# A change to a kernel

A Trainium2 kernel in Tile for eight cores. Each change is traced through the code before it is run; then its result is given, and at the end why.

## The inputs

From the reference program:

~~~python
kernel_name = 'mk_seq_postln_d2_jaxref_r8_374d21'
~~~

The reference program's inputs, by name, type and shape, before any split over the cores:

~~~text
L0_attn_x: bfloat16 [32, 256, 128]
L0_attn_W_qkv: bfloat16 [384, 128]
L0_attn_b_qkv: bfloat16 [384]
L0_attn_W_out: bfloat16 [128, 128]
L0_attn_b_out: bfloat16 [128]
L0_ffn_gate_w: bfloat16 [8, 128]
L0_ffn_w1: bfloat16 [8, 128, 128]
L0_ffn_b1: bfloat16 [8, 128]
L0_ffn_w2: bfloat16 [8, 128, 128]
L0_ffn_b2: bfloat16 [8, 128]
L0_ffn_w3: bfloat16 [8, 128, 128]
L0_ffn_b3: bfloat16 [8, 128]
L0_ffn_sw1: bfloat16 [128, 128]
L0_ffn_sb1: bfloat16 [128]
L0_ffn_sw2: bfloat16 [128, 128]
L0_ffn_sb2: bfloat16 [128]
L0_ffn_sw3: bfloat16 [128, 128]
L0_ffn_sb3: bfloat16 [128]
L1_attn_w_qkv: bfloat16 [128, 384]
L1_attn_b_qkv: bfloat16 [384]
L1_attn_w_out: bfloat16 [128, 128]
L1_attn_b_out: bfloat16 [128]
L1_attn_w_gate: bfloat16 [128, 128]
L1_attn_b_gate: bfloat16 [128]
L1_attn_pos_bias: bfloat16 [44, 16]
L1_ffn_gate_w: bfloat16 [8, 128]
L1_ffn_expert_w: bfloat16 [8, 128, 128]
~~~

## The kernel

This version passes the check below.

~~~python
import numpy as np
import ml_dtypes
import concourse.bass as bass
import concourse.tile as tile
from concourse import mybir
F32 = mybir.dt.float32
BF = mybir.dt.bfloat16
OP = mybir.AluOpType
ACTF = mybir.ActivationFunctionType
AX = mybir.AxisListType
EPS = 1e-5
SLOTS = [4, 3, 2, 1, 0, 8, 6, 16, 12, 32, 24, 64, 48, 128, 96, 192]
PAD = 192
def input_shard_spec():
    return {"L0_attn_x": (("core_a", "core_b", "hbm"), None, None)}
def _bf(a):
    return np.asarray(a, np.float32).astype(ml_dtypes.bfloat16)
def _host_consts():
    h = np.arange(16)
    slopes = 2.0 ** (-h / 2.0)
    i = np.arange(128)
    T = np.exp(-slopes[None, :, None] * np.abs(i[:, None, None] - i[None, None, :]))
    ident = np.eye(128)
    bones = np.zeros((128, 16))
    bones[np.arange(128), np.arange(128) // 8] = 1.0
    sel = np.zeros((128, 8, 128))
    for e in range(8):
        sel[e, e, :] = 1.0
    n = np.arange(256)
    lo, hi = n < 128, n >= 128
    pat = np.stack([np.where(hi, n - 128, 0), np.where(hi, 1, 0), np.where(lo, 128 - n, 0), np.where(lo, 1, 0)]).astype(np.float64)
    augq = np.zeros((4, 32, 256))
    augq[:, 8:12] = pat
    augq[:, 12:16] = pat
    augk = np.zeros((4, 4, 32, 256))
    r8 = np.sqrt(8.0)
    for g in range(4):
        for j in range(4):
            s = slopes[4 * g + j] * r8
            v = np.stack([np.where(lo, -s, 0), np.where(lo, -s * (128 - n), 0), np.where(hi, -s, 0), np.where(hi, -s * (n - 128), 0)])
            vh = _bf(v).astype(np.float64)
            vl = v - vh
            augk[g, j, 8:12] = vh
            augk[g, j, 12:16] = vl
    augq = augq.reshape(128, 256)
    augk = augk.transpose(1, 2, 0, 3).reshape(128, 1024)
    c = np.concatenate([ident, bones, sel.reshape(128, 1024), augq, augk], axis=1)
    return _bf(c), _bf(T.reshape(128, 2048)), np.eye(128, dtype=np.float32)
C_ID, C_BO, C_SEL, C_AQ, C_AK, C_END = 0, 128, 144, 1168, 1424, 2448
def kernel(tc, ins, outs):
    nc = tc.nc
    out = outs[0]
    hc, hT, hI = _host_consts()
    d_c = nc.inline_tensor(hc, name="kc_consts")
    d_T = nc.inline_tensor(hT, name="kc_alibi")
    d_I = nc.inline_tensor(hI, name="kc_ident")
    V, S, P, G = nc.vector, nc.scalar, nc.tensor, nc.gpsimd
    from contextlib import ExitStack
    st = ExitStack()
    with st:
        cp = st.enter_context(tc.sbuf_pool(name="const", bufs=1))
        wp = st.enter_context(tc.sbuf_pool(name="work", bufs=2))
        ps = st.enter_context(tc.psum_pool(name="ps", bufs=1))
        dp = st.enter_context(tc.tile_pool(name="dr", bufs=1, space=bass.MemoryType.DRAM))
        st.enter_context(tc.manual_schedule(engines={mybir.EngineType.Activation}))
        BUFS = {"mm": 2, "s2": 2, "o": 1, "y": 1}
        def bank(tag, shape, dt=F32):
            return ps.tile(shape, dt, tag=tag, bufs=BUFS[tag], name=tag)
        stA = cp.tile([128, 128], BF, name="stA")
        stB = cp.tile([128, 128], BF, name="stB")
        wqe = cp.tile([128, 2, 4, 4, 32], BF, name="wqe")
        V.memset(stA[:], 0.0)
        G.memset(wqe[:], 0.0)
        V.memset(stB[:], 0.0)
        x_sb = cp.tile([128, 8, 128], BF, name="x_sb")
        xv = ins["L0_attn_x"].rearrange("b (t p) c -> p (b t) c", p=128)
        cc_t = cp.tile([128, C_END], BF, name="cc_t")
        wq_sb = cp.tile([128, 3, 128], BF, name="wq_sb")
        bqkv = ins["L0_attn_b_qkv"]
        b1qkv = ins["L1_attn_b_qkv"]
        LD = nc.sync.dma_start
        LD(out=wq_sb[:], in_=ins["L0_attn_W_qkv"].rearrange("(k p) i -> p k i", p=128))
        S.dma_start(out=cc_t[:, 0:C_SEL], in_=d_c[:, 0:C_SEL])
        LD(out=x_sb[:, 0:4, :], in_=xv[:, 0:4, :])
        LD(out=stA[4:12, :].rearrange("g (j r) -> g j r", j=4)[:, :, 0:8], in_=bqkv[0:256].rearrange("(g j d) -> g j d", g=8, j=4))
        LD(out=stA[0:1, :], in_=ins["L0_attn_b_out"][:].unsqueeze(0))
        LD(out=stA[1:2, :], in_=bqkv[256:384].unsqueeze(0))
        S.dma_start(out=cc_t[:, C_AQ:C_END], in_=d_c[:, C_AQ:C_END])
        LD(out=cc_t[:, C_SEL:C_AQ], in_=d_c[:, C_SEL:C_AQ])
        T_sb = cp.tile([128, 16, 128], BF, name="T_sb")
        LD(out=T_sb[:, 0:4], in_=d_T[:, 0:512].rearrange("p (h n) -> p h n", h=4))
        LD(out=T_sb[:, 4:16], in_=d_T[:, 512:2048].rearrange("p (h n) -> p h n", h=12))
        LD(out=x_sb[:, 4:8, :], in_=xv[:, 4:8, :])
        wo_sb = cp.tile([128, 128], BF, name="wo_sb")
        LD(out=wo_sb[:], in_=ins["L0_attn_W_out"][:, :])
        LD(out=stA[2:3, :], in_=ins["L1_attn_b_out"][:].unsqueeze(0))
        LD(out=stA[3:4, :].rearrange("o (d h) -> o d h", d=8), in_=b1qkv[256:384].rearrange("(h d) -> d h", h=16).unsqueeze(0), allow_slow_non_contiguous=True)
        for nm, r, k in [("L0_ffn_b1", 0, 8), ("L0_ffn_sb1", 8, 1), ("L0_ffn_b3", 9, 8), ("L0_ffn_sb3", 17, 1), ("L0_ffn_gate_w", 18, 8), ("L1_ffn_gate_w", 26, 8)]:
            LD(out=stB[r:r + k, :], in_=ins[nm][:].unsqueeze(0) if k == 1 else ins[nm][:, :])
        LD(out=stB[34:36, :], in_=b1qkv[0:256].rearrange("(k c) -> k c", k=2))
        LD(out=stB[36:37, :].rearrange("o (d h) -> o d h", d=8), in_=ins["L1_attn_b_gate"][:].rearrange("(h d) -> d h", h=16).unsqueeze(0), allow_slow_non_contiguous=True)
        idf = cp.tile([128, 128], F32, name="idf")
        LD(out=idf[:], in_=d_I[:, :])
        w1_sb = cp.tile([128, 9, 128], BF, name="w1_sb")
        w3_sb = cp.tile([128, 9, 128], BF, name="w3_sb")
        w2_sb = cp.tile([128, 9, 128], BF, name="w2_sb")
        b2a = cp.tile([128, 128], BF, name="b2a")
        G.memset(b2a[:], 0.0)
        for t, a, b in ((w1_sb, "L0_ffn_w1", "L0_ffn_sw1"), (w3_sb, "L0_ffn_w3", "L0_ffn_sw3"), (w2_sb, "L0_ffn_w2", "L0_ffn_sw2")):
            LD(out=t[:, 8, :], in_=ins[b][:, :])
            LD(out=t[:, 0:8, :], in_=ins[a].rearrange("e d i -> d e i"))
        LD(out=b2a[0:8, :], in_=ins["L0_ffn_b2"][:, :])
        LD(out=b2a[8:9, :], in_=ins["L0_ffn_sb2"][:].unsqueeze(0))
        pbb = cp.tile([128, 44, 16], BF, name="pbb")
        LD(out=pbb[:].rearrange("p a h -> p (a h)"), in_=ins["L1_attn_pos_bias"].rearrange("a h -> (a h)").partition_broadcast(128))
        wqkv1 = cp.tile([128, 384], BF, name="wqkv1")
        LD(out=wqkv1[:], in_=ins["L1_attn_w_qkv"][:, :])
        wg1 = cp.tile([128, 128], BF, name="wg1")
        LD(out=wg1[:], in_=ins["L1_attn_w_gate"][:, :])
        wo1 = cp.tile([128, 128], BF, name="wo1")
        wov = ins["L1_attn_w_out"].rearrange("(h d) o -> d h o", h=16)
        for d in range(8):
            LD(out=wo1[16 * d:16 * d + 16, :], in_=wov[d])
        ew_sb = cp.tile([128, 8, 128], BF, name="ew_sb")
        LD(out=ew_sb[:], in_=ins["L1_ffn_expert_w"].rearrange("e d c -> d e c"))
        vpad = dp.tile([4, PAD + 256, 128], BF, name="vpad")
        cdr = dp.tile([2, 8, 512], BF, name="cdr")
        zt = cp.tile([96, 256], BF, name="zt")
        G.memset(zt[:], 0.0)
        for b in range(4):
            LD(out=vpad[b, 0:PAD, :].rearrange("(p r) c -> p (r c)", p=96), in_=zt[:])
        mhalf = cp.tile([128, 4], F32, name="mhalf")
        G.memset(mhalf[:], -0.5)
        ident = cc_t[:, C_ID:C_ID + 128]
        bones = cc_t[:, C_BO:C_BO + 16]
        augq = cc_t[:, C_AQ:C_AQ + 256]
        augk = cc_t[:, C_AK:C_AK + 1024].rearrange("p (g n) -> p g n", g=4)
        sel = cc_t[:, C_SEL:C_SEL + 1024].rearrange("p (e m) -> p e m", e=8)
        wvT = cp.tile([128, 128], BF, name="wvT")
        pw = bank("mm", [128, 3, 128], BF)
        for k in range(3):
            P.transpose(pw[:, k, :], wq_sb[:, k, :], ident)
        for k in range(2):
            V.tensor_copy(out=wqe[:, k, :, :, 0:8], in_=pw[:, k, :].rearrange("p (g j d) -> p g j d", g=4, j=4))
        S.copy(wvT[:], pw[:, 2, :])
        xT = cp.tile([128, 1024], BF, name="xT")
        def load_xT(hf):
            px = bank("mm", [128, 4, 128], BF)
            for t in range(4):
                P.transpose(px[:, t, :], x_sb[:, 4 * hf + t, :], ident)
            V.tensor_copy(out=xT[:, hf * 512:(hf + 1) * 512], in_=px[:].rearrange("p t c -> p (t c)"))
        load_xT(0)
        pst = bank("mm", [128, 128], BF)
        P.transpose(pst[:], stA[:], ident)
        colA = cp.tile([128, 16], F32, name="colA")
        S.copy(colA[:], pst[:, 0:16])
        def bias_mm(dst, row, start, stop=False, lo=0, hi=128):
            P.matmul(dst, lhsT=sel[:, row, :], rhs=stA[:, lo:hi], start=start, stop=stop, skip_group_check=True)
        colB = cp.tile([128, 40], F32, name="colB")
        bgh = cp.tile([128, 1], F32, name="bgh")
        woT = cp.tile([128, 128], BF, name="woT")
        def late_prep():
            p2 = bank("mm", [128, 128], BF)
            P.transpose(p2[:], stB[:], ident)
            V.tensor_copy(out=colB[:], in_=p2[:, 0:40])
            V.tensor_scalar(out=bgh[:], in0=colB[:, 36:37], scalar1=0.5, scalar2=None, op0=OP.mult)
            p3 = bank("mm", [128, 128], BF)
            P.transpose(p3[:], wo_sb[:], ident)
            V.tensor_copy(out=woT[:], in_=p3[:])
        q_e = cp.tile([128, 4, 4, 256], BF, name="q_e")
        k_e = cp.tile([128, 4, 4, 256], BF, name="k_e")
        va = cp.tile([128, 8, 16, 9], BF, name="va")
        G.memset(va[:, :, :, 8:9], 1.0)
        def proj_v(hf):
            t = 4 * hf
            pv = bank("mm", [128, 4, 128])
            for u in range(4):
                P.matmul(pv[:, u, :], lhsT=xT[:, (t + u) * 128:(t + u + 1) * 128], rhs=wvT[:], start=True, stop=False, skip_group_check=True)
                bias_mm(pv[:, u, :], 1, False, True)
            V.tensor_copy(out=va[:, t:t + 4, :, 0:8], in_=pv[:].rearrange("p t (h d) -> p t h d", h=16))
        def proj_qk(hf, g):
            for k, dst in ((0, q_e), (1, k_e)):
                pq = bank("mm", [128, 512])
                P.matmul(pq[:], lhsT=wqe[:, k, g, :, :].rearrange("p j r -> p (j r)"), rhs=xT[:, hf * 512:(hf + 1) * 512], start=True, stop=True)
                aug = augq if k == 0 else augk[:, g, :]
                V.scalar_tensor_tensor(
                    out=dst[:, g, 2 * hf:2 * hf + 2, :], in0=pq[:].rearrange("p (b n) -> p b n", b=2),
                    scalar=colA[:, 4 + 4 * k + g:5 + 4 * k + g], in1=aug.unsqueeze(1).to_broadcast([128, 2, 256]),
                    op0=OP.add, op1=OP.add)
        x1 = cp.tile([128, 8, 128], F32, name="x1")
        def layer_norm(z, dst, nt, eng):
            stt = wp.tile([128, nt, 6], F32, tag="bnst", name="bnst")
            mv = wp.tile([128, nt, 2], F32, tag="bnmv", name="bnmv")
            for t in range(nt):
                V.bn_stats(out=stt[:, t, :], in_=z[:, t, :])
            for t in range(nt):
                V.bn_aggr(out=mv[:, t, :], in_=stt[:, t, :])
            rs = wp.tile([128, nt], F32, tag="rs", name="rs")
            G.tensor_scalar(out=rs[:], in0=mv[:, :, 1], scalar1=EPS, scalar2=None, op0=OP.add)
            G.tensor_tensor(out=rs[:], in0=rs[:], in1=mhalf[:, 0:nt], op=OP.pow)
            if eng == "V":
                for t in range(nt):
                    V.tensor_scalar(out=dst[:, t, :], in0=z[:, t, :], scalar1=mv[:, t, 0:1], scalar2=rs[:, t:t + 1], op0=OP.subtract, op1=OP.mult)
            else:
                nm = wp.tile([128, nt], F32, tag="nm", name="nm")
                V.scalar_tensor_tensor(out=nm[:], in0=mv[:, :, 0], scalar=-1.0, in1=rs[:], op0=OP.mult, op1=OP.mult)
                for t in range(nt):
                    if eng == "S" or (eng == "SG" and t % 2 == 0):
                        S.activation(out=dst[:, t, :], in_=z[:, t, :], func=ACTF.Identity, scale=rs[:, t:t + 1], bias=nm[:, t:t + 1])
                    else:
                        G.tensor_scalar(out=dst[:, t, :], in0=z[:, t, :], scalar1=rs[:, t:t + 1], scalar2=nm[:, t:t + 1], op0=OP.mult, op1=OP.add)
        o_cur = [None]
        def attn0(b, g, pool_t=False):
            if g == 0:
                o_cur[0] = bank("o", [128, 2, 16, 9])
            o = o_cur[0]
            for pr in range(2):
                p = wp.tile([128, 2, 2, 2, 128], BF, tag="p", bufs=4, name="p")
                s = bank("s2", [128, 2, 2, 2, 128])
                for mb in range(2):
                    for k in range(2):
                        nb = mb if k == 0 else 1 - mb
                        for jj in range(2):
                            j = 2 * pr + jj
                            r = slice(32 * j, 32 * j + 16)
                            P.matmul(s[:, jj, mb, k, :], lhsT=k_e[r, g, b, mb * 128:(mb + 1) * 128], rhs=q_e[r, g, b, nb * 128:(nb + 1) * 128], start=True, stop=True, tile_position=(32 * j, 0))
                S.activation(out=p[:], in_=s[:], func=ACTF.Exp, scale=float(8 ** -0.5))
                h = 4 * g + 2 * pr
                eng = G if (pool_t and pr == 1) else V
                eng.tensor_tensor(out=p[:, :, :, 0, :], in0=p[:, :, :, 0, :], in1=T_sb[:, h:h + 2, :].unsqueeze(2).to_broadcast([128, 2, 2, 128]), op=OP.mult)
                for jj in range(2):
                    for nb in range(2):
                        for mb in range(2):
                            P.matmul(o[:, nb, h + jj, :], lhsT=p[:, jj, mb, 0 if mb == nb else 1, :], rhs=va[:, 2 * b + mb, h + jj, :], start=(mb == 0), stop=(mb == 1))
        def attn0_fin(b):
            o = o_cur[0]
            r = wp.tile([128, 2, 16], F32, tag="rec", name="rec")
            V.reciprocal(out=r[:], in_=o[:, :, :, 8])
            at = wp.tile([128, 2, 16, 8], BF, tag="at", name="at")
            V.tensor_tensor(out=at[:], in0=o[:, :, :, 0:8], in1=r[:].unsqueeze(3).to_broadcast([128, 2, 16, 8]), op=OP.mult)
            pt = bank("mm", [128, 2, 128], BF)
            for t in range(2):
                P.transpose(pt[:, t, :], at[:, t].rearrange("p h d -> p (h d)"), ident)
            aT = wp.tile([128, 2, 128], BF, tag="aT", name="aT")
            V.tensor_copy(out=aT[:], in_=pt[:])
            py = bank("mm", [128, 2, 128])
            for t in range(2):
                P.matmul(py[:, t, :], lhsT=aT[:, t, :], rhs=woT[:], start=True, stop=False, skip_group_check=True)
                bias_mm(py[:, t, :], 0, False)
                P.matmul(py[:, t, :], lhsT=ident, rhs=x_sb[:, 2 * b + t, :], start=False, stop=True, skip_group_check=True)
            layer_norm(py[:], x1[:, 2 * b:2 * b + 2, :], 2, "V")
        gT = [colB[:, 18:26], colB[:, 26:34]]
        cTs = [[cp.tile([128 if l == 0 else 8, 512], BF, name=f"cT{l}{h}") for h in range(2)] for l in range(2)]
        def prep_cT():
            for h in range(2):
                G.memset(cTs[0][h][:], 0.0)
                G.memset(cTs[0][h][0:9, :], 1.0)
        def xpose32(src, nm):
            px = bank("mm", [128, 4, 128])
            for t in range(4):
                P.transpose(px[:, t, :], src[:, t, :], idf[:])
            t32 = wp.tile([128, 512], F32, tag="t32", bufs=1, name="t32")
            S.copy(t32[:], px[:].rearrange("p t c -> p (t c)"))
            tb = wp.tile([128, 512], BF, tag=nm, name=nm)
            V.tensor_copy(out=tb[:], in_=t32[:])
            return t32, tb
        def router(l, hf, t32):
            pl = bank("mm", [128, 4, 8])
            for t in range(4):
                P.matmul(pl[:, t, :], lhsT=t32[:, t * 128:(t + 1) * 128], rhs=gT[l], start=True, stop=True)
            lg = wp.tile([128, 4, 8], F32, tag="lg", name="lg")
            V.tensor_copy(out=lg[:], in_=pl[:])
            m8 = wp.tile([128, 4, 8], F32, tag="m8", name="m8")
            for t in range(4):
                V.max(out=m8[:, t, :], in_=lg[:, t, :])
            ex = wp.tile([128, 4, 8], F32, tag="ex", name="ex")
            V.tensor_tensor(out=ex[:], in0=lg[:], in1=m8[:, :, 0:1].to_broadcast([128, 4, 8]), op=OP.subtract)
            S.activation(out=ex[:], in_=ex[:], func=ACTF.Exp)
            mk = wp.tile([128, 4, 8], F32, tag="mk", name="mk")
            V.tensor_tensor(out=mk[:], in0=lg[:], in1=m8[:, :, 1:2].to_broadcast([128, 4, 8]), op=OP.is_ge)
            em = wp.tile([128, 4, 8], F32, tag="em", name="em")
            V.tensor_tensor(out=em[:], in0=ex[:], in1=mk[:], op=OP.mult)
            sm = wp.tile([128, 4], F32, tag="sm", name="sm")
            V.tensor_reduce(out=sm[:], in_=(ex if l == 0 else em)[:], axis=AX.X, op=OP.add)
            V.reciprocal(out=sm[:], in_=sm[:])
            c = wp.tile([128, 4, 8], BF, tag="c", name="c")
            V.tensor_tensor(out=c[:], in0=em[:], in1=sm[:].unsqueeze(2).to_broadcast([128, 4, 8]), op=OP.mult)
            pc = bank("mm", [8, 4, 128], BF)
            for t in range(4):
                P.transpose(pc[:, t, :], c[:, t, :], ident)
            cT = cTs[l][hf]
            V.tensor_copy(out=cT[0:8, :], in_=pc[:].rearrange("p t c -> p (t c)"))
            cB = wp.tile([128, 8, 512], BF, tag="cB", bufs=2, name="cB")
            if l == 0:
                nc.sync.dma_start(out=cdr[hf, :, :], in_=cT[0:8, :])
                nc.sync.dma_start(out=cB[:], in_=cdr[hf].partition_broadcast(128))
            else:
                for q in range(4):
                    pb = bank("s2", [128, 2, 512])
                    for u in range(2):
                        P.matmul(pb[:, u, :], lhsT=sel[0:8, 2 * q + u, :], rhs=cT[0:8, :], start=True, stop=True)
                    S.copy(cB[:, 2 * q:2 * q + 2, :], pb[:])
            return cT, cB
        x2 = cp.tile([128, 8, 128], F32, name="x2")
        F0 = [None, None]
        def ffn0_pre(hf):
            t32, xb1 = xpose32(x1[:, 4 * hf:4 * hf + 4, :], "xb1")
            F0[hf] = (xb1,) + router(0, hf, t32)
        def ffn0(hf, npool=2):
            xb1, cT, cB = F0[hf]
            y = bank("y", [128, 4, 128])
            for t in range(4):
                P.matmul(y[:, t, :], lhsT=cT[:, t * 128:(t + 1) * 128], rhs=b2a[:], start=(t == 0), stop=False, skip_group_check=True)
            order = [8] + list(range(8))
            for i, e in enumerate(order):
                h1 = bank("mm", [128, 512])
                P.matmul(h1[:], lhsT=w1_sb[:, e, :], rhs=xb1[:], start=True, stop=True)
                sl = wp.tile([128, 512], BF, tag="sl", bufs=4, name="sl")
                S.activation(out=sl[:], in_=h1[:], func=ACTF.Silu, bias=colB[:, e:e + 1])
                h3 = bank("mm", [128, 512])
                P.matmul(h3[:], lhsT=w3_sb[:, e, :], rhs=xb1[:], start=True, stop=True)
                gg = wp.tile([128, 512], BF, tag="gg", bufs=4, name="gg")
                V.scalar_tensor_tensor(out=gg[:], in0=h3[:], scalar=colB[:, 9 + e:10 + e], in1=sl[:], op0=OP.add, op1=OP.mult)
                if e < 8:
                    (G if i % 3 == 1 else V).tensor_tensor(out=gg[:], in0=gg[:], in1=cB[:, e, :], op=OP.mult)
                for t in range(4):
                    P.matmul(y[:, t, :], lhsT=gg[:, t * 128:(t + 1) * 128], rhs=w2_sb[:, e, :], start=False, stop=(i == 8), skip_group_check=True)
            z = wp.tile([128, 4, 128], F32, tag="z", bufs=1, name="z")
            V.tensor_tensor(out=z[:], in0=y[:], in1=x1[:, 4 * hf:4 * hf + 4, :], op=OP.add)
            layer_norm(z[:], x2[:, 4 * hf:4 * hf + 4, :], 4, "SG")
        Mb = cp.tile([128, 17, 16], BF, name="Mb")
        Wb = cp.tile([128, 17, 16], BF, name="Wb")
        wgp = cp.tile([128, 8, 16], BF, name="wgp")
        wvp = cp.tile([128, 8, 16], BF, name="wvp")
        wo1h = cp.tile([128, 128], BF, name="wo1h")
        ewT = cp.tile([128, 8, 128], BF, name="ewT")
        def l1_prep():
            G.tensor_copy(out=wgp[:], in_=wg1[:].rearrange("p (h d) -> p d h", h=16))
            G.tensor_copy(out=wvp[:], in_=wqkv1[:, 256:384].rearrange("p (h d) -> p d h", h=16))
            G.tensor_scalar(out=wo1h[:], in0=wo1[:], scalar1=0.5, scalar2=None, op0=OP.mult)
            for q in range(2):
                pe = bank("mm", [128, 4, 128], BF)
                for e in range(4):
                    P.transpose(pe[:, e, :], ew_sb[:, 4 * q + e, :], ident)
                S.copy(ewT[:, 4 * q:4 * q + 4, :], pe[:])
            pv_, tmp = pbb[:], cp.tile([128, 17, 16], F32, name="ptmp")
            wf = cp.tile([128, 17, 16], F32, name="wf")
            df = cp.tile([128, 44, 16], F32, name="df")
            one = [(slice(3, 4), slice(1, 2)), (slice(1, 2), slice(3, 4)), (slice(6, 15, 2), slice(7, 24, 4)), (slice(15, 16), slice(27, 28))]
            two = [(slice(2, 3), slice(5, 6), slice(2, 3)), (slice(0, 1), slice(9, 10), slice(6, 7)), (slice(5, 14, 2), slice(13, 30, 4), slice(10, 27, 4))]
            zt2 = cp.tile([128, 2, 16], F32, name="zt2")
            def far(a):
                return a[:, 32:44, :].rearrange("p (j u) h -> p h j u", u=4)[:, :, :, 1:4]
            def fold(src, dst, op):
                for s_, t_ in one:
                    G.tensor_copy(out=dst[:, s_, :], in_=src[:, t_, :])
                for s_, t_, u_ in two:
                    V.tensor_tensor(out=dst[:, s_, :], in0=src[:, t_, :], in1=src[:, u_, :], op=op)
                V.tensor_reduce(out=dst[:, 4, :], in_=src.rearrange("p (j u) h -> p h j u", u=4)[:, :, :, 0], axis=AX.X, op=op)
                V.tensor_reduce(out=zt2[:, 0, :], in_=far(src), axis=AX.XY, op=op)
                V.tensor_reduce(out=zt2[:, 1, :], in_=src[:, 30:32, :].rearrange("p i h -> p h i"), axis=AX.X, op=op)
                V.tensor_tensor(out=dst[:, 16, :], in0=zt2[:, 0, :], in1=zt2[:, 1, :], op=op)
            fold(pv_, tmp[:], OP.max)
            G.memset(df[:], 0.0)
            for s_, t_, u_ in two:
                for w_ in (t_, u_):
                    G.tensor_tensor(out=df[:, w_, :], in0=pv_[:, w_, :], in1=tmp[:, s_, :], op=OP.subtract)
            G.tensor_tensor(out=df[:, 0:41:4, :], in0=pv_[:, 0:41:4, :], in1=tmp[:, 4:5, :].to_broadcast([128, 11, 16]), op=OP.subtract)
            G.tensor_tensor(out=df[:, 30:32, :], in0=pv_[:, 30:32, :], in1=tmp[:, 16:17, :].to_broadcast([128, 2, 16]), op=OP.subtract)
            for j in range(3):
                sl3 = slice(33 + 4 * j, 36 + 4 * j)
                G.tensor_tensor(out=df[:, sl3, :], in0=pv_[:, sl3, :], in1=tmp[:, 16:17, :].to_broadcast([128, 3, 16]), op=OP.subtract)
            S.activation(out=df[:], in_=df[:], func=ACTF.Exp)
            fold(df[:], wf[:], OP.add)
            G.tensor_copy(out=Mb[:], in_=tmp[:])
            G.tensor_copy(out=Wb[:], in_=wf[:])
        x3 = cp.tile([128, 8, 128], F32, name="x3")
        kp = [cp.tile([128, 2, PAD + 256], BF, name=f"kp{i}") for i in range(2)]
        for i in range(2):
            G.memset(kp[i][:, :, 0:PAD], 0.0)
        A1 = [None, None]
        def attn1_pre(hf):
            px = bank("mm", [128, 4, 128])
            for t in range(4):
                P.transpose(px[:, t, :], x2[:, 4 * hf + t, :], idf[:])
            x2T = wp.tile([128, 512], BF, tag="x2T", name="x2T")
            S.copy(x2T[:], px[:].rearrange("p t c -> p (t c)"))
            pv = bank("mm", [128, 4, 128])
            for t in range(4):
                P.matmul(pv[:, t, :], lhsT=x2T[:, t * 128:(t + 1) * 128], rhs=wvp[:].rearrange("p d h -> p (d h)"), start=True, stop=False, skip_group_check=True)
                bias_mm(pv[:, t, :], 3, False, True)
            v1 = wp.tile([128, 4, 128], BF, tag="v1", name="v1")
            S.copy(v1[:], pv[:])
            vs = [wp.tile([128, 16, 128], BF, tag="vs", bufs=6, name="vs") for _ in range(4)]
            for i in range(2):
                b = 2 * hf + i
                nc.sync.dma_start(out=vpad[b, PAD:PAD + 256, :].rearrange("(t p) c -> p t c", p=128), in_=v1[:, 2 * i:2 * i + 2, :])
            for i in range(2):
                b = 2 * hf + i
                for t in range(2):
                    r0 = PAD + t * 128
                    nc.sync.dma_start(out=vs[2 * i + t][:, 0:5, :], in_=bass.AP(tensor=vpad[:].tensor, offset=vpad[b, r0 - 4, :].offset, ap=[[128, 128], [1, 640]]))
                    for sl_ in range(5, 15, 2):
                        a_, b_ = SLOTS[sl_], SLOTS[sl_ + 1]
                        src = bass.AP(tensor=vpad[:].tensor, offset=vpad[b, r0 - a_, :].offset, ap=[[128, 128], [(a_ - b_) * 128, 2], [1, 128]])
                        nc.sync.dma_start(out=vs[2 * i + t][:, sl_:sl_ + 2, :], in_=src)
                    nc.sync.dma_start(out=vs[2 * i + t][:, 15, :], in_=vpad[b, r0 - 192:r0 - 64, :])
            pq = bank("mm", [128, 512])
            P.matmul(pq[:], lhsT=wqkv1[:, 0:128], rhs=x2T[:], start=True, stop=True)
            q1 = wp.tile([128, 2, 256], BF, tag="q1", name="q1")
            V.tensor_scalar(out=q1[:].rearrange("p b n -> p (b n)"), in0=pq[:], scalar1=colB[:, 34:35], scalar2=float(8 ** -0.5), op0=OP.add, op1=OP.mult)
            pk = bank("mm", [128, 512])
            P.matmul(pk[:], lhsT=wqkv1[:, 128:256], rhs=x2T[:], start=True, stop=True)
            S.activation(out=kp[hf][:, :, PAD:], in_=pk[:].rearrange("p (b n) -> p b n", b=2), func=ACTF.Identity, bias=colB[:, 35:36])
            pg = bank("mm", [128, 512])
            P.matmul(pg[:], lhsT=wgp[:].rearrange("p d h -> p (d h)"), rhs=x2T[:], start=True, stop=True)
            tg = wp.tile([128, 512], BF, tag="tg", name="tg")
            S.activation(out=tg[:], in_=pg[:], func=ACTF.Tanh, scale=0.5, bias=bgh[:])
            prod = wp.tile([128, 16, 2, 256], BF, tag="prod", bufs=1, name="prod")
            kt = kp[hf]
            def pr_mul(eng, s_, n):
                step = 0 if n == 1 else SLOTS[s_] - SLOTS[s_ + 1]
                w = PAD + 256
                k_ap = bass.AP(tensor=kt[:].tensor, offset=kt[:, :, PAD - SLOTS[s_]:].offset, ap=[kt[:].ap[0], [step, n], [w, 2], [1, 256]])
                eng.tensor_tensor(out=prod[:, s_:s_ + n], in0=q1[:].unsqueeze(1).to_broadcast([128, n, 2, 256]), in1=k_ap, op=OP.mult)
            pr_mul(G, 13, 2)
            pr_mul(V, 0, 5)
            for s_ in (5, 7, 9, 11):
                pr_mul(V, s_, 2)
            pr_mul(V, 15, 1)
            A1[hf] = (vs, prod, tg)
        def attn1(hf):
            T4 = slice(4 * hf, 4 * hf + 4)
            vs, prod, tg = A1[hf]
            gat = bank("y", [128, 4, 128])
            for i in range(2):
                sc = bank("s2", [128, 2, 512])
                scv = sc[:, :, 0:272].rearrange("p t (o h) -> p t o h", o=17)
                for t in range(2):
                    P.matmul(sc[:, t, 0:272], lhsT=ident, rhs=Mb[:].rearrange("p o h -> p (o h)"), start=True, stop=False, skip_group_check=True)
                    for s_ in range(16):
                        P.matmul(sc[:, t, s_ * 16:s_ * 16 + 16], lhsT=prod[:, s_, i, t * 128:(t + 1) * 128], rhs=bones, start=False, stop=False, skip_group_check=True)
                nmx = wp.tile([128, 2, 16], BF, tag="nmx", name="nmx")
                V.tensor_reduce(out=nmx[:], in_=scv.rearrange("p t o h -> p t h o"), axis=AX.X, op=OP.max, negate=True)
                for t in range(2):
                    P.matmul(sc[:, t, 0:272], lhsT=ident, rhs=nmx[:, t:t + 1, :].to_broadcast([128, 17, 16]), start=False, stop=True, skip_group_check=True)
                e1 = wp.tile([128, 2, 17, 16], BF, tag="e1", name="e1")
                S.activation(out=e1[:], in_=scv, func=ACTF.Exp)
                V.tensor_tensor(out=e1[:], in0=e1[:], in1=Wb[:].unsqueeze(1).to_broadcast([128, 2, 17, 16]), op=OP.mult)
                sm = wp.tile([128, 2, 16], F32, tag="asm", name="asm")
                V.tensor_reduce(out=sm[:], in_=e1[:].rearrange("p t o h -> p t h o"), axis=AX.X, op=OP.add)
                rc = wp.tile([128, 2, 16], BF, tag="arc", name="arc")
                with nc.allow_low_precision(reason="bf16 probabilities"):
                    V.reciprocal(out=rc[:], in_=sm[:])
                V.tensor_tensor(out=e1[:, :, 0:16, :], in0=e1[:, :, 0:16, :], in1=rc[:].unsqueeze(2).to_broadcast([128, 2, 16, 16]), op=OP.mult)
                for t in range(2):
                    u = 2 * i + t
                    pvt = wp.tile([128, 16, 8, 16], BF, tag="pvt", bufs=2, name="pvt")
                    V.tensor_tensor(out=pvt[:], in0=vs[u][:].rearrange("p o (d h) -> p o d h", d=8), in1=e1[:, t, 0:16, :].unsqueeze(2).to_broadcast([128, 16, 8, 16]), op=OP.mult)
                    for s_ in range(16):
                        P.matmul(gat[:, u, :], lhsT=pvt[:, s_].rearrange("p d h -> p (d h)"), rhs=ident, start=(s_ == 0), stop=(s_ == 15))
            gd = wp.tile([128, 512], BF, tag="gd", name="gd")
            V.scalar_tensor_tensor(out=gd[:], in0=tg[:], scalar=1.0, in1=gat[:].rearrange("p t c -> p (t c)"), op0=OP.add, op1=OP.mult)
            py = bank("mm", [128, 4, 128])
            for t in range(4):
                P.matmul(py[:, t, :], lhsT=gd[:, t * 128:(t + 1) * 128], rhs=wo1h[:], start=True, stop=False, skip_group_check=True)
                bias_mm(py[:, t, :], 2, False, True)
            z = wp.tile([128, 4, 128], F32, tag="z", bufs=1, name="z")
            V.tensor_tensor(out=z[:], in0=py[:], in1=x2[:, T4, :], op=OP.add)
            layer_norm(z[:], x3[:, T4, :], 4, "SG")
        every = cp.tile([128, 2, 8, 512], BF, name="every")
        def ffn1(hf):
            T4 = slice(4 * hf, 4 * hf + 4)
            t32, x3T = xpose32(x3[:, T4, :], "x3T")
            cT, cB = router(1, hf, t32)
            y = bank("y", [128, 4, 128])
            xs = wp.tile([128, 8, 512], BF, tag="xs", bufs=1, name="xs")
            for q in range(4):
                if q == 3:
                    for e in (6, 7):
                        G.tensor_tensor(out=xs[:, e], in0=x3T[:], in1=cB[:, e], op=OP.mult)
                else:
                    V.tensor_tensor(out=xs[:, 2 * q:2 * q + 2], in0=x3T[:].unsqueeze(1).to_broadcast([128, 2, 512]), in1=cB[:, 2 * q:2 * q + 2], op=OP.mult)
            for e in range(8):
                for t in range(4):
                    P.matmul(y[:, t, :], lhsT=xs[:, e, t * 128:(t + 1) * 128], rhs=ewT[:, e, :], start=(e == 0 and t == 0), stop=(e == 7), skip_group_check=True)
            z = wp.tile([128, 4, 128], F32, tag="z", bufs=1, name="z")
            V.tensor_tensor(out=z[:], in0=y[:], in1=x3[:, T4, :], op=OP.add)
            of = wp.tile([128, 4, 128], BF, tag="of", name="of")
            layer_norm(z[:], of, 4, "SG")
            with tc.collective(replica_groups=[list(range(8))], shared_outs=[every[:, hf]], sems=1) as cc:
                (recv,) = cc.sems
                cc.remote_dma_broadcast_einops(every[:, hf], of[:].rearrange("p t c -> p (t c)"), remote_sem=recv, repeat="R p f -> S p R f")
                cc.wait_inc(recv, 16, acquire=[every[:, hf]])
            ov = out.rearrange("(r hf b) (t p) c -> hf p r b t c", r=8, hf=2, p=128)
            for r in range(8):
                nc.sync.dma_start(out=ov[hf, :, r], in_=every[:, hf, r, :].rearrange("p (b t c) -> p b t c", b=2, t=2))
        proj_qk(0, 0)
        proj_v(0)
        attn0(0, 0)
        for g in range(1, 4):
            proj_qk(0, g)
            attn0(0, g)
        late_prep()
        load_xT(1)
        attn0_fin(0)
        attn0(1, 0, True)
        proj_v(1)
        for g in range(4):
            proj_qk(1, g)
            if g:
                attn0(1, g, True)
        prep_cT()
        attn0_fin(1)
        attn0(2, 0, True)
        attn0(2, 1, True)
        ffn0_pre(0)
        attn0(2, 2, True)
        attn0(2, 3, True)
        attn0_fin(2)
        ffn0(0)
        for g in range(4):
            attn0(3, g, True)
        attn0_fin(3)
        l1_prep()
        ffn0_pre(1)
        attn1_pre(0)
        attn1(0)
        ffn0(1)
        ffn1(0)
        attn1_pre(1)
        attn1(1)
        ffn1(1)
~~~

## The check

Each version is built for the chip and then run in the instruction-level simulator with its race detector on. The run must end, and the outputs must be finite and agree with the reference within bounds. A version can fail by a data race, a semaphore race, a deadlock, NaN or inf, wrong values, a read of memory that it has not written, or a refusal by the build. The simulator fills memory that was never written with NaN and refuses most reads of bytes that still belong to an earlier tile. Tile gives a tile its slot at its first write; tiles of one tag take their slots in the order in which the code first writes them, while other ready work may be reordered; a deadlock over slots is found when the kernel is built.

## Change 1, to the kernel above

~~~diff
--- before.py
+++ after.py
@@ -63,12 +63,14 @@
         ps = st.enter_context(tc.psum_pool(name="ps", bufs=1))
         dp = st.enter_context(tc.tile_pool(name="dr", bufs=1, space=bass.MemoryType.DRAM))
         st.enter_context(tc.manual_schedule(engines={mybir.EngineType.Activation}))
-        BUFS = {"mm": 2, "s2": 2, "o": 1, "y": 1}
+        BUFS = {"mm": 2, "s2": 2, "o": 2}
         def bank(tag, shape, dt=F32):
             return ps.tile(shape, dt, tag=tag, bufs=BUFS[tag], name=tag)
         stA = cp.tile([128, 128], BF, name="stA")
         stB = cp.tile([128, 128], BF, name="stB")
         wqe = cp.tile([128, 2, 4, 4, 32], BF, name="wqe")
+        stE = cp.tile([128, 128], BF, name="stE")
+        V.memset(stE[:], 0.0)
         V.memset(stA[:], 0.0)
         G.memset(wqe[:], 0.0)
         V.memset(stB[:], 0.0)
@@ -82,10 +84,11 @@
         LD(out=wq_sb[:], in_=ins["L0_attn_W_qkv"].rearrange("(k p) i -> p k i", p=128))
         S.dma_start(out=cc_t[:, 0:C_SEL], in_=d_c[:, 0:C_SEL])
         LD(out=x_sb[:, 0:4, :], in_=xv[:, 0:4, :])
-        LD(out=stA[4:12, :].rearrange("g (j r) -> g j r", j=4)[:, :, 0:8], in_=bqkv[0:256].rearrange("(g j d) -> g j d", g=8, j=4))
+        LD(out=stE[0:8, :].rearrange("g (j r) -> g j r", j=4)[:, :, 0:8], in_=bqkv[0:256].rearrange("(g j d) -> g j d", g=8, j=4))
         LD(out=stA[0:1, :], in_=ins["L0_attn_b_out"][:].unsqueeze(0))
         LD(out=stA[1:2, :], in_=bqkv[256:384].unsqueeze(0))
-        S.dma_start(out=cc_t[:, C_AQ:C_END], in_=d_c[:, C_AQ:C_END])
+        S.dma_start(out=cc_t[:, C_AQ:C_AK + 256], in_=d_c[:, C_AQ:C_AK + 256])
+        S.dma_start(out=cc_t[:, C_AK + 256:C_END], in_=d_c[:, C_AK + 256:C_END])
         LD(out=cc_t[:, C_SEL:C_AQ], in_=d_c[:, C_SEL:C_AQ])
         T_sb = cp.tile([128, 16, 128], BF, name="T_sb")
         LD(out=T_sb[:, 0:4], in_=d_T[:, 0:512].rearrange("p (h n) -> p h n", h=4))
@@ -131,6 +134,8 @@
             LD(out=vpad[b, 0:PAD, :].rearrange("(p r) c -> p (r c)", p=96), in_=zt[:])
         mhalf = cp.tile([128, 4], F32, name="mhalf")
         G.memset(mhalf[:], -0.5)
+        ebase = cp.tile([128, 1, 1], F32, name="ebase")
+        G.memset(ebase[:], float(np.e))
         ident = cc_t[:, C_ID:C_ID + 128]
         bones = cc_t[:, C_BO:C_BO + 16]
         augq = cc_t[:, C_AQ:C_AQ + 256]
@@ -151,7 +156,7 @@
             V.tensor_copy(out=xT[:, hf * 512:(hf + 1) * 512], in_=px[:].rearrange("p t c -> p (t c)"))
         load_xT(0)
         pst = bank("mm", [128, 128], BF)
-        P.transpose(pst[:], stA[:], ident)
+        P.transpose(pst[:], stE[:], ident)
         colA = cp.tile([128, 16], F32, name="colA")
         S.copy(colA[:], pst[:, 0:16])
         def bias_mm(dst, row, start, stop=False, lo=0, hi=128):
@@ -185,7 +190,7 @@
                 aug = augq if k == 0 else augk[:, g, :]
                 V.scalar_tensor_tensor(
                     out=dst[:, g, 2 * hf:2 * hf + 2, :], in0=pq[:].rearrange("p (b n) -> p b n", b=2),
-                    scalar=colA[:, 4 + 4 * k + g:5 + 4 * k + g], in1=aug.unsqueeze(1).to_broadcast([128, 2, 256]),
+                    scalar=colA[:, 4 * k + g:4 * k + g + 1], in1=aug.unsqueeze(1).to_broadcast([128, 2, 256]),
                     op0=OP.add, op1=OP.add)
         x1 = cp.tile([128, 8, 128], F32, name="x1")
         def layer_norm(z, dst, nt, eng):
@@ -209,11 +214,11 @@
                         S.activation(out=dst[:, t, :], in_=z[:, t, :], func=ACTF.Identity, scale=rs[:, t:t + 1], bias=nm[:, t:t + 1])
                     else:
                         G.tensor_scalar(out=dst[:, t, :], in0=z[:, t, :], scalar1=rs[:, t:t + 1], scalar2=nm[:, t:t + 1], op0=OP.mult, op1=OP.add)
-        o_cur = [None]
+        o_cur = [None] * 4
         def attn0(b, g, pool_t=False):
             if g == 0:
-                o_cur[0] = bank("o", [128, 2, 16, 9])
-            o = o_cur[0]
+                o_cur[b] = bank("o", [128, 2, 16, 9])
+            o = o_cur[b]
             for pr in range(2):
                 p = wp.tile([128, 2, 2, 2, 128], BF, tag="p", bufs=4, name="p")
                 s = bank("s2", [128, 2, 2, 2, 128])
@@ -233,7 +238,7 @@
                         for mb in range(2):
                             P.matmul(o[:, nb, h + jj, :], lhsT=p[:, jj, mb, 0 if mb == nb else 1, :], rhs=va[:, 2 * b + mb, h + jj, :], start=(mb == 0), stop=(mb == 1))
         def attn0_fin(b):
-            o = o_cur[0]
+            o = o_cur[b]
             r = wp.tile([128, 2, 16], F32, tag="rec", name="rec")
             V.reciprocal(out=r[:], in_=o[:, :, :, 8])
             at = wp.tile([128, 2, 16, 8], BF, tag="at", name="at")
@@ -275,7 +280,7 @@
                 V.max(out=m8[:, t, :], in_=lg[:, t, :])
             ex = wp.tile([128, 4, 8], F32, tag="ex", name="ex")
             V.tensor_tensor(out=ex[:], in0=lg[:], in1=m8[:, :, 0:1].to_broadcast([128, 4, 8]), op=OP.subtract)
-            S.activation(out=ex[:], in_=ex[:], func=ACTF.Exp)
+            G.tensor_tensor(out=ex[:], in0=ebase[:].to_broadcast([128, 4, 8]), in1=ex[:], op=OP.pow)
             mk = wp.tile([128, 4, 8], F32, tag="mk", name="mk")
             V.tensor_tensor(out=mk[:], in0=lg[:], in1=m8[:, :, 1:2].to_broadcast([128, 4, 8]), op=OP.is_ge)
             em = wp.tile([128, 4, 8], F32, tag="em", name="em")
@@ -303,31 +308,37 @@
             return cT, cB
         x2 = cp.tile([128, 8, 128], F32, name="x2")
         F0 = [None, None]
+        Y0 = [None, None]
         def ffn0_pre(hf):
             t32, xb1 = xpose32(x1[:, 4 * hf:4 * hf + 4, :], "xb1")
             F0[hf] = (xb1,) + router(0, hf, t32)
-        def ffn0(hf, npool=2):
+        def ffn0(hf, lo, hi):
             xb1, cT, cB = F0[hf]
-            y = bank("y", [128, 4, 128])
-            for t in range(4):
-                P.matmul(y[:, t, :], lhsT=cT[:, t * 128:(t + 1) * 128], rhs=b2a[:], start=(t == 0), stop=False, skip_group_check=True)
+            if lo == 0:
+                Y0[hf] = bank("o", [128, 4, 128])
+            y = Y0[hf]
             order = [8] + list(range(8))
-            for i, e in enumerate(order):
-                h1 = bank("mm", [128, 512])
-                P.matmul(h1[:], lhsT=w1_sb[:, e, :], rhs=xb1[:], start=True, stop=True)
+            for i in range(lo, hi):
+                e = order[i]
+                hh = bank("s2", [128, 2, 512])
+                P.matmul(hh[:, 0], lhsT=w1_sb[:, e, :], rhs=xb1[:], start=True, stop=True)
+                P.matmul(hh[:, 1], lhsT=w3_sb[:, e, :], rhs=xb1[:], start=True, stop=True)
                 sl = wp.tile([128, 512], BF, tag="sl", bufs=4, name="sl")
-                S.activation(out=sl[:], in_=h1[:], func=ACTF.Silu, bias=colB[:, e:e + 1])
-                h3 = bank("mm", [128, 512])
-                P.matmul(h3[:], lhsT=w3_sb[:, e, :], rhs=xb1[:], start=True, stop=True)
+                S.activation(out=sl[:], in_=hh[:, 0], func=ACTF.Silu, bias=colB[:, e:e + 1])
                 gg = wp.tile([128, 512], BF, tag="gg", bufs=4, name="gg")
-                V.scalar_tensor_tensor(out=gg[:], in0=h3[:], scalar=colB[:, 9 + e:10 + e], in1=sl[:], op0=OP.add, op1=OP.mult)
+                V.scalar_tensor_tensor(out=gg[:], in0=hh[:, 1], scalar=colB[:, 9 + e:10 + e], in1=sl[:], op0=OP.add, op1=OP.mult)
                 if e < 8:
-                    (G if i % 3 == 1 else V).tensor_tensor(out=gg[:], in0=gg[:], in1=cB[:, e, :], op=OP.mult)
+                    (G if i in (1, 3, 5, 7) else V).tensor_tensor(out=gg[:], in0=gg[:], in1=cB[:, e, :], op=OP.mult)
                 for t in range(4):
-                    P.matmul(y[:, t, :], lhsT=gg[:, t * 128:(t + 1) * 128], rhs=w2_sb[:, e, :], start=False, stop=(i == 8), skip_group_check=True)
-            z = wp.tile([128, 4, 128], F32, tag="z", bufs=1, name="z")
-            V.tensor_tensor(out=z[:], in0=y[:], in1=x1[:, 4 * hf:4 * hf + 4, :], op=OP.add)
-            layer_norm(z[:], x2[:, 4 * hf:4 * hf + 4, :], 4, "SG")
+                    P.matmul(y[:, t, :], lhsT=gg[:, t * 128:(t + 1) * 128], rhs=w2_sb[:, e, :], start=(i == 0 and t == 0), stop=False, skip_group_check=True)
+                if i == 1:
+                    for t in range(4):
+                        P.matmul(y[:, t, :], lhsT=cT[:, t * 128:(t + 1) * 128], rhs=b2a[:], start=False, stop=False, skip_group_check=True)
+                if i == 3:
+                    for t in range(4):
+                        P.matmul(y[:, t, :], lhsT=idf[:], rhs=x1[:, 4 * hf + t, :], start=False, stop=False, skip_group_check=True)
+        def ffn0_ln(hf):
+            layer_norm(Y0[hf][:], x2[:, 4 * hf:4 * hf + 4, :], 4, "S")
         Mb = cp.tile([128, 17, 16], BF, name="Mb")
         Wb = cp.tile([128, 17, 16], BF, name="Wb")
         wgp = cp.tile([128, 8, 16], BF, name="wgp")
@@ -379,6 +390,7 @@
         for i in range(2):
             G.memset(kp[i][:, :, 0:PAD], 0.0)
         A1 = [None, None]
+        GA = [None, None]
         def attn1_pre(hf):
             px = bank("mm", [128, 4, 128])
             for t in range(4):
@@ -412,6 +424,9 @@
             pk = bank("mm", [128, 512])
             P.matmul(pk[:], lhsT=wqkv1[:, 128:256], rhs=x2T[:], start=True, stop=True)
             S.activation(out=kp[hf][:, :, PAD:], in_=pk[:].rearrange("p (b n) -> p b n", b=2), func=ACTF.Identity, bias=colB[:, 35:36])
+            A1[hf] = (vs, x2T, q1)
+        def attn1_prod(hf):
+            vs, x2T, q1 = A1[hf]
             pg = bank("mm", [128, 512])
             P.matmul(pg[:], lhsT=wgp[:].rearrange("p d h -> p (d h)"), rhs=x2T[:], start=True, stop=True)
             tg = wp.tile([128, 512], BF, tag="tg", name="tg")
@@ -429,11 +444,12 @@
                 pr_mul(V, s_, 2)
             pr_mul(V, 15, 1)
             A1[hf] = (vs, prod, tg)
-        def attn1(hf):
-            T4 = slice(4 * hf, 4 * hf + 4)
+        def attn1(hf, i):
             vs, prod, tg = A1[hf]
-            gat = bank("y", [128, 4, 128])
-            for i in range(2):
+            if i == 0:
+                GA[hf] = bank("o", [128, 4, 128])
+            gat = GA[hf]
+            if True:
                 sc = bank("s2", [128, 2, 512])
                 scv = sc[:, :, 0:272].rearrange("p t (o h) -> p t o h", o=17)
                 for t in range(2):
@@ -447,11 +463,12 @@
                 e1 = wp.tile([128, 2, 17, 16], BF, tag="e1", name="e1")
                 S.activation(out=e1[:], in_=scv, func=ACTF.Exp)
                 V.tensor_tensor(out=e1[:], in0=e1[:], in1=Wb[:].unsqueeze(1).to_broadcast([128, 2, 17, 16]), op=OP.mult)
-                sm = wp.tile([128, 2, 16], F32, tag="asm", name="asm")
-                V.tensor_reduce(out=sm[:], in_=e1[:].rearrange("p t o h -> p t h o"), axis=AX.X, op=OP.add)
+                for t in range(2):
+                    for s_ in range(17):
+                        P.matmul(sc[:, t, 272:288], lhsT=ident, rhs=e1[:, t, s_, :], start=False, stop=(s_ == 16), skip_group_check=True)
                 rc = wp.tile([128, 2, 16], BF, tag="arc", name="arc")
                 with nc.allow_low_precision(reason="bf16 probabilities"):
-                    V.reciprocal(out=rc[:], in_=sm[:])
+                    V.reciprocal(out=rc[:], in_=sc[:, :, 272:288])
                 V.tensor_tensor(out=e1[:, :, 0:16, :], in0=e1[:, :, 0:16, :], in1=rc[:].unsqueeze(2).to_broadcast([128, 2, 16, 16]), op=OP.mult)
                 for t in range(2):
                     u = 2 * i + t
@@ -459,21 +476,23 @@
                     V.tensor_tensor(out=pvt[:], in0=vs[u][:].rearrange("p o (d h) -> p o d h", d=8), in1=e1[:, t, 0:16, :].unsqueeze(2).to_broadcast([128, 16, 8, 16]), op=OP.mult)
                     for s_ in range(16):
                         P.matmul(gat[:, u, :], lhsT=pvt[:, s_].rearrange("p d h -> p (d h)"), rhs=ident, start=(s_ == 0), stop=(s_ == 15))
+        def attn1_fin(hf):
+            T4 = slice(4 * hf, 4 * hf + 4)
+            tg, gat = A1[hf][2], GA[hf]
             gd = wp.tile([128, 512], BF, tag="gd", name="gd")
             V.scalar_tensor_tensor(out=gd[:], in0=tg[:], scalar=1.0, in1=gat[:].rearrange("p t c -> p (t c)"), op0=OP.add, op1=OP.mult)
             py = bank("mm", [128, 4, 128])
             for t in range(4):
                 P.matmul(py[:, t, :], lhsT=gd[:, t * 128:(t + 1) * 128], rhs=wo1h[:], start=True, stop=False, skip_group_check=True)
-                bias_mm(py[:, t, :], 2, False, True)
-            z = wp.tile([128, 4, 128], F32, tag="z", bufs=1, name="z")
-            V.tensor_tensor(out=z[:], in0=py[:], in1=x2[:, T4, :], op=OP.add)
-            layer_norm(z[:], x3[:, T4, :], 4, "SG")
+                bias_mm(py[:, t, :], 2, False)
+                P.matmul(py[:, t, :], lhsT=idf[:], rhs=x2[:, 4 * hf + t, :], start=False, stop=True, skip_group_check=True)
+            layer_norm(py[:], x3[:, T4, :], 4, "S")
         every = cp.tile([128, 2, 8, 512], BF, name="every")
         def ffn1(hf):
             T4 = slice(4 * hf, 4 * hf + 4)
             t32, x3T = xpose32(x3[:, T4, :], "x3T")
             cT, cB = router(1, hf, t32)
-            y = bank("y", [128, 4, 128])
+            y = bank("o", [128, 4, 128])
             xs = wp.tile([128, 8, 512], BF, tag="xs", bufs=1, name="xs")
             for q in range(4):
                 if q == 3:
@@ -481,53 +500,60 @@
                         G.tensor_tensor(out=xs[:, e], in0=x3T[:], in1=cB[:, e], op=OP.mult)
                 else:
                     V.tensor_tensor(out=xs[:, 2 * q:2 * q + 2], in0=x3T[:].unsqueeze(1).to_broadcast([128, 2, 512]), in1=cB[:, 2 * q:2 * q + 2], op=OP.mult)
+            for t in range(4):
+                P.matmul(y[:, t, :], lhsT=t32[:, t:512:4], rhs=idf[:], start=(t == 0), stop=False, skip_group_check=True)
             for e in range(8):
                 for t in range(4):
-                    P.matmul(y[:, t, :], lhsT=xs[:, e, t * 128:(t + 1) * 128], rhs=ewT[:, e, :], start=(e == 0 and t == 0), stop=(e == 7), skip_group_check=True)
-            z = wp.tile([128, 4, 128], F32, tag="z", bufs=1, name="z")
-            V.tensor_tensor(out=z[:], in0=y[:], in1=x3[:, T4, :], op=OP.add)
+                    P.matmul(y[:, t, :], lhsT=xs[:, e, t:512:4], rhs=ewT[:, e, :], start=False, stop=(e == 7), skip_group_check=True)
             of = wp.tile([128, 4, 128], BF, tag="of", name="of")
-            layer_norm(z[:], of, 4, "SG")
+            layer_norm(y[:], of, 4, "S")
             with tc.collective(replica_groups=[list(range(8))], shared_outs=[every[:, hf]], sems=1) as cc:
                 (recv,) = cc.sems
                 cc.remote_dma_broadcast_einops(every[:, hf], of[:].rearrange("p t c -> p (t c)"), remote_sem=recv, repeat="R p f -> S p R f")
                 cc.wait_inc(recv, 16, acquire=[every[:, hf]])
-            ov = out.rearrange("(r hf b) (t p) c -> hf p r b t c", r=8, hf=2, p=128)
+            ov = out.rearrange("(r hf b) n c -> hf r (b n c)", r=8, hf=2)
             for r in range(8):
-                nc.sync.dma_start(out=ov[hf, :, r], in_=every[:, hf, r, :].rearrange("p (b t c) -> p b t c", b=2, t=2))
-        proj_qk(0, 0)
-        proj_v(0)
-        attn0(0, 0)
-        for g in range(1, 4):
+                nc.sync.dma_start(out=ov[hf, r].rearrange("(p f) -> p f", p=128), in_=every[:, hf, r, :])
+        for g in range(4):
             proj_qk(0, g)
             attn0(0, g)
-        late_prep()
-        load_xT(1)
-        attn0_fin(0)
-        attn0(1, 0, True)
-        proj_v(1)
+            if g == 0:
+                proj_v(0)
+            attn0(1, g, g > 0)
+            if g == 2:
+                late_prep()
+                prep_cT()
+                load_xT(1)
         for g in range(4):
             proj_qk(1, g)
-            if g:
-                attn0(1, g, True)
-        prep_cT()
-        attn0_fin(1)
-        attn0(2, 0, True)
-        attn0(2, 1, True)
-        ffn0_pre(0)
-        attn0(2, 2, True)
-        attn0(2, 3, True)
+            if g == 0:
+                proj_v(1)
+                attn0_fin(0)
+                attn0_fin(1)
+            attn0(2, g, True)
+            attn0(3, g, True)
+            if g == 1:
+                l1_prep()
+                ffn0_pre(0)
         attn0_fin(2)
-        ffn0(0)
-        for g in range(4):
-            attn0(3, g, True)
         attn0_fin(3)
-        l1_prep()
+        ffn0(0, 0, 4)
         ffn0_pre(1)
+        ffn0(0, 4, 9)
+        ffn0(1, 0, 3)
+        ffn0_ln(0)
+        ffn0(1, 3, 6)
         attn1_pre(0)
-        attn1(0)
-        ffn0(1)
+        ffn0(1, 6, 9)
+        attn1_prod(0)
+        ffn0_ln(1)
+        attn1(0, 0)
+        attn1_pre(1)
+        attn1(0, 1)
+        attn1_prod(1)
+        attn1_fin(0)
+        attn1(1, 0)
         ffn1(0)
-        attn1_pre(1)
-        attn1(1)
+        attn1(1, 1)
+        attn1_fin(1)
         ffn1(1)
~~~

### Trace

1. The diff, hunk by hunk.
- `BUFS`: tags "mm" 2, "s2" 2, "o" 2; tag "y" is dropped.
- New `stE` takes the q/k bias rows at 0:8; `stA` keeps rows 0..3; the constant load is split in two.
- New `ebase` [128,1,1] F32, set to e.
- `pst` transposes `stE`; the `colA` index loses its offset of 4.
- `o_cur` has one entry per batch.
- The router's Exp becomes a `pow` on GpSimd.
- `ffn0` runs by ranges, with `hh` in "s2", `Y0` in "o" and the residual added through `idf`; `ffn0_ln` is new.
- `attn1_pre` is split into `attn1_pre` and `attn1_prod`; `attn1` runs by i, with `GA` in "o"; the sums go to `sc[:, t, 272:288]`; `attn1_fin` is new.
- `ffn1` uses strided token columns, and the output view changes.
- The call order at the bottom is rewritten.

2. PSUM space. An "s2" tile is [128,2,2,2,128] F32 = 4096 bytes, so two banks. "mm" 2 + "s2" 4 + "o" 2 = 8 banks. The Trainium skill's PSUM page gives 8 banks of 2 KiB per partition, so this fits exactly. `Y0`, `GA` and `y` are [128,4,128] F32, one bank each.

3. Could the "o" slots block? First writes are o(0), o(1), o(2), o(3), Y0[0], Y0[1], GA[0], GA[1], y(0), y(1). `attn0_fin(0)` and `attn0_fin(1)` stand before `attn0(2, 0)`, and fins 2 and 3 before `ffn0(0, 0, 4)`. `ffn0_ln(0)` and `ffn0_ln(1)` stand before `attn1(0, 0)`, so GA[0] and GA[1] find slots. `attn1_fin(0)` precedes `ffn1(0)`, and `attn1_fin(1)` precedes `ffn1(1)`. There are never more than two live, so no cycle.

4. Tag "vs", 6 slots. `attn1_pre(0)` takes 4. `attn1(0, 0)` reads vs[0] and vs[1], after which `attn1_pre(1)` needs 4: two unused and those two. `attn1(0, 1)` still holds vs[2] and vs[3]. 2 + 4 = 6, exact. `prod` has bufs=1: its readers in `attn1(0, 1)` come before `attn1_prod(1)` writes it. Closed.

5. Bias indices. `stE[0:8]` holds row g of 8 = 4·k + g, since bqkv[0:256] is eight groups of 32. After the transpose `colA[:, 4k+g]` is that column; k=1, g=3 gives 7, the last. `V.memset(stE[:], 0.0)` covers the rest. `bias_mm` uses rows 0..3 of `stA`, which the remaining loads fill. Closed.

6. Router `pow`. The base e is written by `G.memset(ebase[:], float(np.e))`, and the exponent is `lg - max`, at most 0, so the result is finite and equals exp. All operands are SBUF, so GpSimd's lack of a PSUM port does not matter. Closed.

7. `ffn0` accumulation. At i=0, t=0, `start=(i == 0 and t == 0)` clears the bits of the whole bank. The t=1..3 matmuls find clear bits and overwrite; later ones add. The `b2a` term comes at i=1 and the `idf` residual at i=3, each once: ranges (0,4),(4,9) and (0,3),(3,6),(6,9) cover i=0..8. `layer_norm` with "S" leaves only `mv` and `rs` to GpSimd, both in SBUF. Closed.

8. Are columns 272:288 of `sc` summed onto stale data? The Mb matmul with start=True on bank t clears that bank's bits, and only columns 0:272 are then set. The s_=0 matmul at 272:288 therefore overwrites and 16 more add, giving the 17-slot sum. `V.reciprocal` reads it afterwards through one PSUM input. Closed.

9. Output order. `t32[:, t:512:4]` and `xs[:, e, t:512:4]` put token 4p+t on partition p. The view `(p f)` with f = 512 gives partition p rows 4p..4p+3 of the 512 tokens. The bytes match.

10. Call order, first loop. g=0 runs `proj_qk(0, 0)`, then `attn0(0, 0)`, and only then `if g == 0: proj_v(0)`. Does `attn0(0, 0)` need the values of `proj_v(0)`? Its last lines are `P.matmul(o[:, nb, h + jj, :], lhsT=p[...], rhs=va[:, 2 * b + mb, h + jj, :], ...)`. With b=0, g=0, pr=0, jj=0, mb=0 this reads `va[:, 0, 0, :]`, all 9 columns; the trips together read blocks 0 and 1, heads 0..3.

11. Who writes those bytes earlier? Only `G.memset(va[:, :, :, 8:9], 1.0)`, which is column 8. Columns 0:8 have one writer, the copy in `proj_v`: `V.tensor_copy(out=va[:, t:t + 4, :, 0:8], ...)`. For hf=0 that call stands after the whole of `attn0(0, 0)`. Before the change `proj_v(0)` stood between `proj_qk(0, 0)` and `attn0(0, 0)`.

12. Could scheduling move the copy ahead? Dependencies follow the order in which the code traces accesses: the matmul read comes first and the later copy is a write after read on the same bytes. Reordering ready work has to keep that edge, so the copy waits for the read. `va` is a const tile with a slot from the memset of column 8, so the other eight columns are unwritten, not another tile's data.

13. Extent. The eight value columns in `o[:, nb, 0..3, 0:8]` for batch 0 come from unwritten bytes, filled with NaN in the simulator. `attn0_fin(0)` would carry them through `at`, `py` and `layer_norm` into x1. The middle trip g=1 reads heads 4..7 after `proj_v(0)`, so it is sound; `attn0(1, 0)` follows `proj_v(0)` too. In the second loop `proj_v(1)` precedes `attn0(2, 0)`, and `load_xT(1)` at g=2 precedes it, so that half is sound.

14. Other moves. `late_prep` at g=2 precedes `attn0_fin(0)`, which reads `woT`; `prep_cT` and `l1_prep` precede their readers. No second fault shows.

15. Forecast: the one fault found is certain on every schedule, a matmul read of `va` columns 0:8 before any write. It should be met in the first attention block, at the read of never-written memory.

Verdict before the run: it reads memory that it has not written, or goes out of bounds (chance of passing: 3 in 100).

### Result

The version read memory that it had not written, or went out of bounds.

~~~text
concourse.bass_interp.WorkerFailure: Worker process crashed during simulation: 1 (exit code 1), 2 (exit code 1), 3 (exit code 1), 4 (exit code 1), 5 (exit code 1), 6 (exit code 1), 7 (exit code 1), 8 (exit code 1)
Worker 1 raised RuntimeError: Attempt to read data for sbuf tensor va_211 (id: 36) accessed memory that's partially uninitialized
(The other workers' errors are in this exception's `raised`, and on stderr.)
~~~

## Trying a fix

Steps 10 and 11 found it: "va_211" is the tile `va`, which the message on worker 1 calls partially uninitialized, since only its column 8 is set when `attn0(0, 0)` reads. A repair must issue `proj_v(0)` before that call; only this half has the slip.

~~~diff
--- before.py
+++ after.py
@@ -517,7 +517,7 @@
         for g in range(4):
             proj_qk(0, g)
-            attn0(0, g)
             if g == 0:
                 proj_v(0)
+            attn0(0, g)
             attn0(1, g, g > 0)
             if g == 2:
~~~

With `proj_v(0)` first, `va` blocks 0 to 3 hold all nine columns before any attention matmul reads them. It takes its one "mm" bank after the two of `proj_qk(0, 0)`, whose readers need nothing from it, so no slot cycle arises. The build already passed with the same tiles. What remains is a fault hidden behind this early stop, in the `pow`, the sums at 272:288 or the new output order; none shows in the code. Chance of passing: 88 in 100.

The patched version passed the check.

The run confirms that `proj_v(0)` ahead of `attn0(0, g)` removes the refused read and that no second fault stops this version in the simulator; the patched version was not run on a chip. The patch cures the fault. It gives up only the placing of `proj_v(0)` behind `attn0(0, 0)`. Calling `proj_v(0)` ahead of the loop would serve as well. No run tested the change's other hunks alone.

## Why change 1 failed

The deciding rule is that a plain matmul's read of SBUF must find every byte it covers already written, shown by the simulator's message, together with the call order in the code. Before the change `proj_v(0)` was called ahead of `attn0(0, 0)`. In the failing version nothing holds the read back until the copy has run; on a chip the matmul would multiply by whatever SBUF held, so heads 0 to 3 of batch 0 would be wrong by the code's own data flow (not run).

The trace in hindsight. Steps 10 to 12 decided it, and they hold.

Step 6 is too strong where it says that the result "equals exp": `ebase` is F32, so its base is e rounded, and the result is only close to exp. The patched version's outputs stayed within the bounds.

Step 7 is incomplete where it says that `layer_norm` "leaves only `mv` and `rs` to GpSimd": GpSimd also reads `mhalf`, which lies in SBUF too, so its conclusion holds.

The patched version, which differs from the failing one only in the call order, agrees in the simulator with what the trace closed on the PSUM count, the "o" and "vs" slots, the `sc` columns 272:288 and the output order, though no run tested any of these alone.

To carry over. When calls are reordered, check for each consumer whose order against a producer changed that every byte it reads, not just one memset column, is still written by an earlier call, on every trip and in particular on the first.
